# A change to a kernel

A Trainium2 kernel in raw Bass. Each change is traced through the code before it is run; then its result is given, and at the end why.

## The inputs

From the reference program:

~~~python
kernel_name = 'mk_hybrid_d1_jaxref_r4_aa5c6a'
~~~

The reference program's inputs, by name, type and shape:

~~~text
L0_attn_a_x: float32 [4, 1024, 256]
L0_attn_a_M_init: float32 [256, 256]
L0_attn_a_eta_w: float32 [256]
L0_attn_a_eta_b: float32 [1]
L0_attn_a_alpha_w: float32 [256]
L0_attn_a_alpha_b: float32 [1]
L0_attn_a_gate_w: float32 [256]
L0_attn_a_gate_b: float32 [1]
L0_attn_a_vg_w1: float32 [256, 256]
L0_attn_a_vg_w2: float32 [256, 256]
L0_attn_b_Wqkv: float32 [768, 256]
L0_attn_b_bqkv: float32 [768]
L0_attn_b_Wo: float32 [256, 256]
L0_attn_b_bo: float32 [256]
L0_ffn_gate_w: float32 [8, 256]
L0_ffn_w_gate: float32 [8, 256, 352]
L0_ffn_w_up: float32 [8, 256, 352]
L0_ffn_w_down: float32 [8, 352, 256]
L0_ffn_sw_gate: float32 [256, 352]
L0_ffn_sw_up: float32 [256, 352]
L0_ffn_sw_down: float32 [352, 256]
L0_ffn_shared_gate_w: float32 [1, 256]
~~~

## The kernel

This version passes the check below. Parts that the changes do not touch are left out, as marked.

~~~python
import concourse.bass as bass
from concourse import mybir
from contextlib import ExitStack
F32 = mybir.dt.float32
I32 = mybir.dt.int32
U32 = mybir.dt.uint32
BF16 = mybir.dt.bfloat16
ALU = mybir.AluOpType
ACT = mybir.ActivationFunctionType
AX = mybir.AxisListType
P = 128
B, S, D = 4, 1024, 256
TOKENS = B * S
NT = TOKENS // P
KD = D // P
E, TOPK, I = 8, 2, 352
# ... lines 17 to 23 left out
SRC = 6
# ... lines 25 to 35 left out
def ffn_phase(nc, tag, X, stats, ident, ones, work, W, weights_loaded, xn_d, ys, store=None):
# ... lines 37 to 39 left out
    with ctx:
        sb = lambda n, s, d=F32: ctx.enter_context(nc.sbuf_tensor(f"{tag}_{n}", s, d))
        sem = lambda n: new_semaphore(nc, sems, f"{tag}_{n}")
        GS = 4
        got = work[:, 0:GS * TOPK, :].rearrange("p (s k) d -> p s k d", k=TOPK)
        rows = iter(range(GS * TOPK, NT))
        row = lambda: work[:, next(rows), :]
# ... lines 47 to 69 left out
        both = choices()
# ... lines 71 to 95 left out
        ps = [ctx.enter_context(nc.psum_tensor(f"{tag}_ps{i}", [P, 512], F32)) for i in range(8)]
# ... lines 97 to 157 left out
        def _(pool):
# ... lines 159 to 199 left out
            if store is not None:
                out_pt, stored = store
                for t in range(0, NT, GS):
                    pool.wait_ge(got_used, t + GS)
                    pool.dma_start(out_pt[:, t:t + GS, :], X[:, t:t + GS, :]).then_inc(stored, 16)
# ... lines 205 to 252 left out
        def _(dve):
# ... lines 254 to 275 left out
            def choose(k):
# ... lines 277 to 279 left out
                nc.vector.tensor_reduce(mx[k][:, :], at, AX.X, ALU.max)
# ... lines 281 to 285 left out
                nc.vector.tensor_reduce(ix[:, :], eq[:, :, :], AX.X, ALU.min)
# ... lines 287 to 289 left out
                if k == 0:
                    nc.vector.scalar_tensor_tensor(lg2[:, :, :], pk[0][:, :, :], -3.0e38, lg[:, :, 0:E],
                                                   ALU.mult, ALU.add)
                    dve.drain().then_inc(chosen, 1)
                else:
                    nc.vector.tensor_tensor(both[:, :, :], pk[0][:, :, :], pk[1][:, :, :], ALU.add)
                    nc.vector.tensor_tensor(gap[:, :], mx[0][:, :], mx[1][:, :], ALU.subtract)
                    dve.drain().then_inc(chosen, 1)
            by_e = lambda ap: ap.rearrange("p (t e) -> p e t", e=E)
            def counts():
# ... lines 300 to 303 left out
                nc.vector.tensor_tensor_scan(flat(cum), one256[:, :], flat(tot), 0.0, ALU.mult, ALU.add)
                dve.drain()
                nc.vector.tensor_tensor(exc[:, :, :], cum[:, :, :], tot[:, :, :], ALU.subtract)
                dve.drain()
                nc.vector.tensor_tensor(cnt[:, :], cum[:, :, NT - 1], exc[:, :, 0], ALU.subtract)
                dve.drain()
                nc.vector.tensor_scalar(cnti[:, :], cnt[:, :], float(P - 1), None, ALU.add)
# ... lines 311 to 315 left out
                nc.vector.tensor_tensor_scan(bend[:, :], one256[:, 0:E], nblk[:, :], 0.0, ALU.mult, ALU.add)
                dve.drain()
                nc.vector.tensor_tensor(base[:, :], bend[:, :], nblk[:, :], ALU.subtract)
                dve.drain()
                nc.vector.scalar_tensor_tensor(base[:, :], base[:, :], float(P), exc[:, :, 0], ALU.mult, ALU.subtract)
                dve.drain()
            def positions():
                nc.vector.tensor_tensor(slot[:, :, :], exc[:, :, :],
                                        base[:, :, None].to_broadcast([P, E, NT]), ALU.add)
                dve.drain()
                nc.vector.tensor_tensor(slot[:, :, :], slot[:, :, :], by_e(psR[0]), ALU.add)
                dve.drain()
                for k in range(TOPK):
                    nc.vector.tensor_tensor(eq[:, :, :], pk[k][:, :, :], slot[:, :, :].rearrange("p e t -> p t e"), ALU.mult)
                    dve.drain()
                    nc.vector.tensor_reduce(posf[:, k * NT:(k + 1) * NT], eq[:, :, :], AX.X, ALU.add)
# ... lines 332 to 340 left out
            def one_hots(i):
                c = slice(i * PIECE, (i + 1) * PIECE)
# ... lines 343 to 353 left out
            def slots():
# ... lines 355 to 360 left out
                nc.vector.tensor_tensor(place[:, :], place[:, :], of_lane, ALU.add)
                dve.drain()
                nc.vector.tensor_tensor(place[:, :], place[:, :], empty[:, :], ALU.add)
                dve.drain()
                nc.vector.tensor_scalar(slots_i[:, :, 1], place[:, :], -float(P), None, ALU.add)
# ... lines 366 to 368 left out
            def block_experts():
# ... lines 370 to 372 left out
                nc.vector.tensor_reduce(bex[:, :], ble[:, :, :], AX.X, ALU.add)
# ... lines 374 to 382 left out
            def add_shared(n, u, t):
                dve.wait_ge(d_done, n + 1)
                nc.vector.scalar_tensor_tensor(X[:, t, :], psD[:, 0:D], sg[:, bass.ds(t, 1)], X[:, t, :],
                                               ALU.mult, ALU.add).then_inc(d_used, 1)
# ... lines 387 to 392 left out
            def combine(t, s, count):
                for k in range(TOPK):
                    for i in range(2):
                        if k == 0:
                            dve.wait_ge(got_loaded[s + i], count)
                        last = nc.vector.scalar_tensor_tensor(X[:, t + i, :], got[:, s + i, k, :],
                                                              cw[k][:, bass.ds(t + i, 1)], X[:, t + i, :],
                                                              ALU.mult, ALU.add)
# ... lines 401 to 403 left out
                if store is None:
                    for i in range(2):
                        nc.vector.bn_stats(stats[:, t + i, :], X[:, t + i, :])
# ... lines 407 to 440 left out
        def _(pe):
            def transpose_rows(bank, u):
                for k in range(KD):
                    last = nc.tensor.transpose(bank[:, k * P:(k + 1) * P], src[u][:, k * P:(k + 1) * P], ident[:, :])
# ... lines 445 to 455 left out
            pe.wait_ge(weights_loaded[0], weights_loaded[1])
# ... lines 457 to 478 left out
            def rows_in(n, b, k, loaded):
                if k == "routed":
                    pe.wait_ge(src_loaded[b], loaded)
# ... lines 482 to 486 left out
            def gate_up(n, u, e):
# ... lines 488 to 492 left out
                for half, (bank, done) in enumerate(((psG, g_done), (psU, u_done))):
                    for k in range(KD):
                        last = nc.tensor.matmul(bank[u][:, 0:I], srcT[u][:, k, :],
                                                W["gate_up"][:, k, e, half * I:(half + 1) * I],
                                                start=(k == 0), stop=(k == KD - 1))
                    last.then_inc(done, 1)
            def hidden_T(n, u):
# ... lines 500 to 502 left out
                for k in range(KI):
                    last = nc.tensor.transpose(psH[:, k * P:(k + 1) * P], hid[u][:, k * P:(k + 1) * P], ident[:, :])
# ... lines 505 to 521 left out
            def step(n, n0, u, k, i=0, known=None, more=False):
# ... lines 523 to 527 left out
                if here + 1 < NS:
                    nk = kind(here + 1)
                    loaded = None
                    if nk == "routed":
                        j = here + 1 - NA
                        loaded = i * 16 + (j // SRC + 1) * 16
                    rows_in(n + 1, buffer(here + 1, 0, nk), nk, loaded)
# ... lines 535 to 562 left out
NC = S // CHUNK
HALVES = P // CHUNK
# ... lines 565 to 567 left out
def memory_phase(nc, tag, X, x_loaded, stats, ident, ones, work, m0T, w1T, w2T, weights_loaded, rates_w, rates_b, gate_w, gate_b, later_loads):
# ... lines 569 to 571 left out
    with ctx:
# ... lines 573 to 590 left out
        half = sb("half", [P, HALVES])
# ... lines 592 to 609 left out
        ps = [ctx.enter_context(nc.psum_tensor(f"{tag}_ps{i}", [P, 512], F32)) for i in range(8)]
# ... lines 611 to 613 left out
        TB = NT // B
        consts = sem("consts"); var_done = sem("var_done"); std_done = sem("std_done")
        ss_done = sem("ss_done"); nrm_done = sem("nrm_done"); meanw_done = sem("meanw_done")
        n_ready = sem("n_ready"); T_done = sem("T_done"); xT_ready = sem("xT_ready"); mean_done = sem("mean_done")
# ... lines 618 to 631 left out
        def _(pool):
# ... lines 633 to 636 left out
            nc.gpsimd.memset(half[:, :], 0.0)
# ... lines 638 to 640 left out
            nc.gpsimd.memset(half[0:CHUNK, 0:1], 1.0 / CHUNK)
            nc.gpsimd.memset(half[CHUNK:P, 1:2], 1.0 / CHUNK)
# ... lines 643 to 657 left out
        def _(act):
            nc.scalar.preload_act_table(ACT.Sqrt)
            def scales(b):
                tiles = slice(b * TB, (b + 1) * TB)
                act.wait_ge(var_done, b + 1)
                nc.scalar.activation(rstd[:, tiles], mv[:, tiles, 1], ACT.Sqrt, bias=eps[:, :]).then_inc(std_done, 1)
                act.wait_ge(ss_done, b + 1)
                nc.scalar.sqrt(nrm[:, tiles], ss[:, tiles]).then_inc(nrm_done, 1)
# ... lines 666 to 715 left out
        def _(dve):
            nc.vector.memset(eps[:, :], EPS)
            def statistics(t):
                nc.vector.bn_stats(st[:, t, :], X[:, t, :])
            def scales(b):
                tiles = slice(b * TB, (b + 1) * TB)
# ... lines 722 to 726 left out
                nc.vector.reciprocal(rstd[:, tiles], rstd[:, tiles])
                dve.drain()
                nc.vector.tensor_tensor(ss[:, tiles], mv[:, tiles, 1], rstd[:, tiles], ALU.mult)
                dve.drain()
                nc.vector.tensor_tensor(ss[:, tiles], ss[:, tiles], rstd[:, tiles], ALU.mult)
                dve.drain()
                nc.vector.tensor_scalar(ss[:, tiles], ss[:, tiles], float(D), NORM_EPS ** 2,
                                        ALU.mult, ALU.max).then_inc(ss_done, 1)
                dve.wait_ge(nrm_done, b + 1)
                nc.vector.reciprocal(nrm[:, tiles], nrm[:, tiles])
# ... lines 737 to 739 left out
                halves = half[:, None, :].to_broadcast([P, TB, HALVES])
                nc.vector.tensor_tensor(mean_w[:, tiles, 0:HALVES], nrm[:, tiles, None].to_broadcast([P, TB, HALVES]),
                                        halves, ALU.mult)
                nc.vector.tensor_copy(mean_w[:, tiles, HALVES:], halves).then_inc(meanw_done, 1)
            def normalise(t, u):
                nc.vector.tensor_scalar(xn[u][:, :], X[:, t, :], mv[:, t, 0:1], rstd[:, bass.ds(t, 1)],
                                        ALU.subtract, ALU.mult).then_inc(n_ready, 1)
# ... lines 747 to 766 left out
            dve.wait_ge(*weights_loaded)
# ... lines 768 to 770 left out
            nc.vector.tensor_reduce(seq[:, :], ident[0:ROWS, 0:ROWS].rearrange("p (t b) -> p b t", b=B), AX.X, ALU.add)
# ... lines 772 to 783 left out
            for k in range(KD):
                means = psM[:, k * NT * 4:(k + 1) * NT * 4].rearrange("p (b i c) -> p b i c", b=B, c=2 * HALVES)
                for b in range(B):
                    nc.vector.tensor_tensor(tb(xT[:, k, :, :, CHUNK + 1])[:, b], means[:, b, :, HALVES:],
                                            tb(keys(k).rearrange("p (t b) -> p t b", b=B))[:, b], ALU.subtract)
# ... lines 789 to 791 left out
            nc.vector.tensor_tensor(kks[:, :], kk2[:, 0, :], kk2[:, 1, :], ALU.add).then_inc(kk_ready, 1)
            with dve.Fori(0, NC // 2) as tt:
                for u in range(2):
# ... lines 795 to 798 left out
                    nc.vector.tensor_reduce(ea[:, t, :], sig[u][:, :, 0:CHUNK], AX.X, ALU.add).then_inc(ea_ready, 1)
# ... lines 800 to 805 left out
            nc.vector.tensor_scalar(fl(dec), psK[:, 256 + ROWS:256 + 2 * ROWS], MIN_DECAY - 1.0, None, ALU.add)
# ... lines 807 to 809 left out
            nc.vector.tensor_scalar(fl(dec), fl(cdec), 1.0, None, ALU.add)
# ... lines 811 to 821 left out
            def step(tq, v, no_result, first=False):
# ... lines 823 to 838 left out
                for j in range(KD):
                    dve.wait_ge(h_ready, t * KD + (j + 1))
                    nc.vector.tensor_reduce(hs[:, j, :], h[q][:, j, :, c, :], AX.X, ALU.add).then_inc(hs_ready, 1)
# ... lines 842 to 844 left out
                nc.vector.tensor_tensor(e[:, :, :], psE[:, 0:KD * B].rearrange("p (k b) -> p k b", k=KD),
                                        ye[v % 2][:, :, :, 1], ALU.add)
# ... lines 847 to 852 left out
                nc.vector.tensor_tensor(prods[:, :, :], prod[:, 0, :, :], prod[:, 1, :, :], ALU.add).then_inc(prods_ready, 1)
# ... lines 854 to 857 left out
                nc.vector.tensor_tensor(n2c[:, :], n2c[:, :], t2[:, 0, :], ALU.add)
                dve.drain()
                nc.vector.tensor_tensor(n2c[:, :], n2c[:, :], t2[:, 1, :], ALU.add)
# ... lines 861 to 863 left out
                nc.vector.tensor_scalar(scl[:, :], root[:, :], 1e-6, None, ALU.add)
# ... lines 865 to 882 left out
            def statistics(tq, v):
                dve.drain()
                for i in range(2):
                    nc.vector.bn_stats(stats[:, pair_tile(tq, v, i), :], X[:, pair_tile(tq, v, i), :])
            def result(tq, v, i):
                t = pair_tile(tq, v, i)
                dve.wait_ge(f_done, tq * 8 + (v - 2) * 2 + (i + 1))
                nc.vector.tensor_tensor(X[:, t, :], X[:, t, :], psF[:, 0:D], ALU.add).then_inc(f_used, 1)
# ... lines 891 to 900 left out
        def _(pe):
            def rows_in(t, u, first=False):
                pe.wait_ge(n_ready, t + 1)
                if not first:
                    pe.wait_ge(xT_ready, t - 1)
                for k in range(KD):
                    last = nc.tensor.transpose(psT[u][:, k * P:(k + 1) * P], xn[u][:, k * P:(k + 1) * P], ident[:, :])
# ... lines 908 to 950 left out
            def result_hidden(tq, v, i):
                q = 0 if v >= 2 else 1
                b = v % 2 * 2 + i
                count = tq * 8 + (v - 2) * 2 + i
                if not (isinstance(tq, int) and tq == 0 and v == 2 and i == 0):
                    pe.wait_ge(f_used, count)
# ... lines 957 to 959 left out
            def result_outputs(tq, v, i):
# ... lines 961 to 963 left out
                for o in range(KD):
                    last = nc.tensor.matmul(psF[:, o * P:(o + 1) * P], y[q][:, o, b, :, :].rearrange("p c s -> p (c s)"),
                                            ident[:, :], start=False, stop=(o == KD - 1), skip_group_check=True)
                last.then_inc(f_done, 1)
            def step(tq, v, no_result, first=False, last_step=False):
# ... lines 969 to 1001 left out
                for o in range(KD):
                    last = nc.tensor.matmul(psE[0:ROWS, D + o * P:D + (o + 1) * P], ET[:, o, :, :].rearrange("p t b -> p (t b)"),
                                            ident[:, :], start=True, stop=True)
# ... lines 1005 to 1022 left out
                    result_outputs(NC // 4, v, i)
HEADS, HD = 16, 16
GROUP = 4
NG = HEADS // GROUP
CT = 4
CW = CT * P
# ... lines 1029 to 1038 stand in the diff
SHARE = UNITS // SLOTS
# ... lines 1040 to 1045 stand in the diff
        self.ks = [sb(f"ks{g}", [MROWS, GROUP, S], BF16) for g in range(NG)]
        self.va = [sb(f"va{g}", [P, QT, GROUP * VC]) for g in range(NG)]
        self.mx = [sb(f"mx{v}", [P, UNITS]) for v in range(2)]
        self.mxr = sb("mxr", [P, QT * GROUP])
        self.zeros = sb("zeros", [P, QT * GROUP])
        self.mx3 = sb("mx3", [P, QT, GROUP, 3], BF16)
        self.mxT = [sb(f"mxT{v}", [GROUP * 3, S], BF16) for v in range(2)]
        self.loaded = [sem(f"loaded{g}") for g in range(NG)]
        self.v_loaded = [sem(f"v_loaded{g}") for g in range(NG)]
        self.unit_done = sem("unit_done")
        self.unit_used = sem("unit_used")
        self.mx_ready = sem("mx_ready")
        self.mxT_done = sem("mxT_done")
        self.mxT_ready = sem("mxT_ready")
        self.mx_rows = [sem(f"mx_rows{g}") for g in range(NG)]
        self.rows_ready = sem("rows_ready")
def following(b, g):
# ... lines 1063 to 1078 stand in the diff
def by_columns(nc, out, stationary, moving):
    for j in range(0, P, 32):
        last = nc.tensor.matmul(out[j:j + 32, :], stationary[:, j:j + 32], moving, start=True, stop=True,
                                tile_position=(0, j), skip_group_check=True)
    return last
def maximum_products(nc, a, bank, g, v):
    q, r = divmod(v, GROUP)
    for h in range(2):
        product = by_columns(nc, bank[:, h, :], a.qs[g][0:KROWS, r, q * P:(q + 1) * P],
                             a.ks[g][0:KROWS, r, h * HALF:(h + 1) * HALF])
    return product
def maximum_reduction(nc, a, bank, g, v):
    return nc.vector.tensor_reduce(a.mx[g % 2][:, v:v + 1], bank[:, :, :].rearrange("p h k -> p (h k)"), AX.X, ALU.max)
def maximum_parts(nc, pool, a, g, found):
    pool.wait_ge(*found)
    mx = a.mx[g % 2]
    part = lambda i: a.mx3[:, :, :, i].rearrange("p q r -> p (q r)")
    nc.gpsimd.tensor_tensor(part(0), mx[:, :], a.zeros[:, :], ALU.add)
    pool.drain()
    nc.gpsimd.tensor_tensor(a.mxr[:, :], mx[:, :], part(0), ALU.subtract)
    pool.drain()
    nc.gpsimd.tensor_copy(part(1), a.mxr[:, :])
    pool.drain()
    nc.gpsimd.tensor_tensor(part(2), a.mxr[:, :], part(1), ALU.subtract).then_inc(a.mx_ready, 1)
def maxima_rows(nc, pe, a, bank, identb, b, g, v, bank_free):
# ... lines 1104 to 1106 left out
    for q in range(QT // 2):
        last = nc.tensor.matmul(bank[0:GROUP * 3, q * P:(q + 1) * P],
                                a.mx3[:, v * (QT // 2) + q, :, :].rearrange("p r c -> p (r c)"),
                                identb[:, :], start=True, stop=True)
    last.then_inc(a.mxT_done, 1)
def maxima_out(nc, act, a, bank, b, g, v):
    act.wait_ge(a.mxT_done, before(b, g, 2) + (v + 1))
    nc.scalar.copy(a.mxT[g % 2][:, v * HALF:(v + 1) * HALF], bank[0:GROUP * 3, :]).then_inc(a.mxT_ready, 1)
def place_rows(sp, a, b, g):
    sp.wait_ge(a.mxT_ready, before(b, g, 2) + 2)
    for r in range(GROUP):
        sp.dma_start(a.qs[g][KROWS:MROWS, r, :], a.mxT[g % 2][r * 3:(r + 1) * 3, :]).then_inc(a.mx_rows[g], 16)
def attention_phase(nc, tag, X, stats, ident, identb, wqk, wv, bqk, bv, bo, weights_loaded, qk_d, v_d, O):
    ctx = ExitStack()
    sems = []
    ctx.callback(release, nc, sems)
    with ctx:
# ... lines 1124 to 1132 stand in the diff
    with ctx:
        sb = lambda n, s, d=F32: ctx.enter_context(nc.sbuf_tensor(f"{tag}_{n}", s, d))
        sem = lambda n: new_semaphore(nc, sems, f"{tag}_{n}")
        xn = [sb(f"xn{j}", [P, D]) for j in range(CT)]
        xT = [sb(f"xT{u}", [P, KD, CW]) for u in range(2)]
        mv = sb("mv", [P, NT, 2]); rstd = sb("rstd", [P, NT]); eps = sb("eps", [P, 1])
        NM = 2 * KD
        parts = [[sb(f"parts{u}{m}", [P, 3, CW], BF16) for m in range(NM)] for u in range(2)]
        rest = [sb(f"rest{m}", [P, CW]) for m in range(NM)]
        vt = [[sb(f"vt{u}{j}", [P, HEADS, VC]) for j in range(CT)] for u in range(2)]
        ps = [ctx.enter_context(nc.psum_tensor(f"{tag}_ps{i}", [P, 512], F32)) for i in range(6)]
        psT, psQ, psV = ps[0:2], ps[2:4], ps[4:6]
        psS = ctx.enter_context(nc.psum_tensor(f"{tag}_psS", [P, 2, HALF], F32))
        var_done = sem("var_done"); std_done = sem("std_done")
        n_ready = sem("n_ready"); T_done = sem("T_done"); xT_ready = sem("xT_ready")
        qk_done = sem("qk_done"); hi_ready = sem("hi_ready"); rest_ready = sem("rest_ready")
        mid_ready = sem("mid_ready"); lo_ready = sem("lo_ready")
# ... lines 1150 to 1155 stand in the diff
        def early_maxima(c, i):
            first = ((c - BESIDE) * MAX_AT + i) * PER
            return early[first:first + PER] if c >= BESIDE else []
        block = ctx.enter_context(nc.Block())
        @block.sync
        def _(sp):
            for c in range(NCH):
                u = c % 2
# ... lines 1164 to 1204 stand in the diff
            act.wait_ge(var_done, 1)
            nc.scalar.activation(rstd[:, :], mv[:, :, 1], ACT.Sqrt, bias=eps[:, :]).then_inc(std_done, 1)
            def rows_out(c):
                act.wait_ge(T_done, c + 1)
                for k in range(KD):
                    last = nc.scalar.copy(xT[c % 2][:, k, :], psT[k][:, :])
# ... lines 1211 to 1217 stand in the diff
                nc.scalar.copy(parts[c % 2][m][:, 1, :], rest[m][:, :]).then_inc(mid_ready, 1)
            rows_out(0)
# ... lines 1220 to 1226 stand in the diff
                        middle(c, m - 1)
                middle(c, NM - 1)
                if c == NCH - 1:
                    for v in range(2):
                        maxima_out(nc, act, a, psT[v], 0, 0, v)
                if c + 1 < NCH:
                    rows_out(c + 1)
        @block.vector
        def _(dve):
            nc.vector.memset(eps[:, :], EPS)
            for u in range(2):
                for j in range(CT):
                    nc.vector.memset(vt[u][j][:, :, HD:VC], 1.0)
            for t in range(NT):
                nc.vector.bn_aggr(mv[:, t, :], stats[:, t, :])
# ... lines 1242 to 1245 left out
            def rows(c):
                for j in range(CT):
                    t = c * CT + j
                    nc.vector.tensor_scalar(xn[j][:, :], X[:, t, :], mv[:, t, 0:1], rstd[:, t:t + 1],
                                            ALU.subtract, ALU.mult).then_inc(n_ready, 1)
# ... lines 1251 to 1254 left out
            rows(0)
            dve.wait_ge(*weights_loaded)
            for c in range(NCH):
                u = c % 2
                if c + 1 < NCH:
                    dve.wait_ge(T_done, c + 1)
                    rows(c + 1)
                if c >= 2:
                    dve.wait_ge(v_stored[u], c // 2 * 16 * CT)
                for m in range(NM):
                    dve.wait_ge(hi_ready, c * NM + m + 1)
# ... lines 1266 to 1272 stand in the diff
                    nc.vector.tensor_tensor(vt[u][j][:, :, 0:HD],
                                            psV[j % 2][:, 0:D].rearrange("p (h d) -> p h d", d=HD),
                                            bv[:, :].rearrange("p (h d) -> p h d", d=HD), ALU.add).then_inc(v_ready, 1)
                    maxima(c, NM + j)
        @block.tensor
        def _(pe):
            def rows_in(c):
                pe.wait_ge(n_ready, c * CT + CT)
                if c:
                    pe.wait_ge(xT_ready, c)
                for k in range(KD):
                    for j in range(CT):
                        last = nc.tensor.transpose(psT[k][:, j * P:(j + 1) * P], xn[j][:, k * P:(k + 1) * P], ident[:, :])
                last.then_inc(T_done, 1)
# ... lines 1287 to 1293 stand in the diff
            rows_in(0)
            pe.wait_ge(*weights_loaded)
            for c in range(NCH):
                u = c % 2
                pe.wait_ge(xT_ready, c + 1)
                for m in range(NM):
                    if c * NM + m >= 2:
                        pe.wait_ge(rest_ready, c * NM + m - 1)
                    for k in range(KD):
                        last = nc.tensor.matmul(psQ[m % 2][:, :], wqk[:, k, m * P:(m + 1) * P], xT[u][:, k, :],
# ... lines 1304 to 1306 left out
                if c == NCH - 1:
                    for v in range(2):
                        maxima_rows(nc, pe, a, psT[v], identb, 0, 0, v, None)
                if c + 1 < NCH:
                    rows_in(c + 1)
                for j in range(CT):
                    if c * CT + j >= 2:
                        pe.wait_ge(v_ready, c * CT + j - 1)
                    for k in range(KD):
                        last = nc.tensor.matmul(psV[j % 2][:, 0:D], xT[u][:, k, j * P:(j + 1) * P], wv[:, k, :],
                                                start=(k == 0), stop=(k == KD - 1))
                    last.then_inc(v_done, 1)
                    maxima(c, NM + j)
# ... lines 1320 to 1328 left out
SUMS_T = (2, QT + 2)
def units_before(b, g, s):
    uses = lambda g, s: len(taken_along(b, g, s)[2]) + (s in SUMS_T)
    here = sum(uses(gg, x) for gg in range(g) for x in range(SLOTS)) + sum(uses(g, x) for x in range(s))
    return b * (NG * (UNITS + len(SUMS_T))) + here, here % 2
def exps_of(b, g):
    uses = []
    for s in range(SLOTS):
        uses += [(s, r) for r in range(GROUP)]
# ... lines 1338 to 1344 stand in the diff
    with ctx:
        sb = lambda n, s, d=F32: ctx.enter_context(nc.sbuf_tensor(f"{tag}_{n}", s, d))
        sem = lambda n: new_semaphore(nc, sems, f"{tag}_{n}")
        qs, ks, va, loaded, v_loaded = a.qs, a.ks, a.va, a.loaded, a.v_loaded
        mxT_ready, mx_rows = a.mxT_ready, a.mx_rows
        pt = [sb(f"pt{v}", [P, GROUP, HALF]) for v in range(2)]
        osb = [sb(f"osb{h}", [P, HALF]) for h in range(2)]
        rden = [sb(f"rden{h}", [P, QT // 2, GROUP]) for h in range(2)]
# ... lines 1353 to 1357 left out
        e_done = sem("e_done"); p_ready = sem("p_ready"); pv_done = sem("pv_done")
        o_ready = sem("o_ready")
        EARLY = 4
        exps_before = lambda b, g, s, r: before(b, g, SLOTS * GROUP) + (s * GROUP + r)
        block = ctx.enter_context(nc.Block())
        @block.sync
        def _(sp):
# ... lines 1365 to 1370 stand in the diff
                            load_one(sp, a, pb + 1, pg, n, qk_d, v_d)
                    if in_range(*following(b, g)):
                        place_rows(sp, a, *following(b, g))
        @block.gpsimd
        def _(pool):
            def parts(b, g):
# ... lines 1377 to 1382 stand in the diff
        def _(act):
            nc.scalar.preload_act_table(ACT.Exp)
            def exps(b, g, s, r, first=False):
                use = exps_of(b, g).index((s, r))
                act.wait_ge(e_done, exps_before(b, g, s, r) + 1)
                if not first:
                    act.wait_ge(pv_done, before(b, g, 2 * SLOTS) + 2 * (s - 1))
                nc.scalar.activation(pt[s % 2][:, r, :], psE[use % E_BANKS][:, :], ACT.Exp,
                                     scale=HD ** -0.5).then_inc(p_ready, 1)
            def sums_out(b, g, h):
                act.wait_ge(pv_done, before(b, g, 2 * SLOTS) + 2 * (h + 1) * QT)
                nc.scalar.copy(osb[h][:, :], psO[:, :]).then_inc(o_ready, 1)
            def slots(b, g, which, first=False, last=False):
                for s in which:
                    if s == 1 and not first:
                        sums_out(*(b, g - 1) if g else (b - 1, NG - 1), 1)
                    if s == QT + 1:
                        sums_out(b, g, 0)
                    for r in range(GROUP):
# ... lines 1402 to 1406 left out
            for b in range(B):
                for g in range(NG):
# ... lines 1409 to 1412 left out
            sums_out(B - 1, NG - 1, 1)
        @block.vector
        def _(dve):
            nc.vector.memset(psO[:, :], 0.0).then_inc(psO_cleared, 1)
            def divide(b, g, h, use, bank):
                dve.wait_ge(s_done, use + 1)
                view = psS[bank][:, 0, :].rearrange("p (t r c) -> p t r c", r=GROUP, c=32)
                nc.vector.reciprocal(rden[h][:, :, :], view[:, :, :, HD])
                dve.drain()
                tiles = bass.ds(b * QT + h * (QT // 2), QT // 2)
                nc.vector.tensor_tensor(O[:, tiles, g * GROUP * HD:(g + 1) * GROUP * HD]
                                        .rearrange("p t (r c) -> p t r c", c=HD), view[:, :, :, 0:HD],
                                        rden[h][:, :, :, None].to_broadcast([P, QT // 2, GROUP, HD]),
                                        ALU.mult).then_inc(s_used, 1)
            def slots(b, g, which, first=False):
                for s in which:
# ... lines 1429 to 1434 left out
                    if s == SUMS_T[0] and not first:
                        divide(*(b, g - 1) if g else (b - 1, NG - 1), 1, use, bank)
# ... lines 1437 to 1442 left out
            for b in range(B):
                for g in range(NG):
# ... lines 1445 to 1447 left out
            use, bank = units_before(B - 1, NG - 1, SLOTS)
            divide(B - 1, NG - 1, 1, use, bank)
        @block.tensor
        def _(pe):
            def bank_of_exps(b, g, use, first=False):
                uses = exps_of(b, g)
                if use < E_BANKS:
                    if not first:
                        pe.wait_ge(p_ready, before(b, g, SLOTS * GROUP) + (use - E_BANKS + 1))
# ... lines 1457 to 1461 left out
            def scores(b, g, s, r, first=False):
                half, kt = divmod(s, QT)
                bank = bank_of_exps(b, g, exps_of(b, g).index((s, r)), first)
                by_columns(nc, bank[:, :], ks[g][0:MROWS, r, kt * P:(kt + 1) * P],
                           qs[g][0:MROWS, r, half * HALF:(half + 1) * HALF]).then_inc(e_done, 1)
            def sums(b, g, s, part, first=False):
                half, kt = divmod(s, QT)
                if part == 0:
                    pe.wait_ge(p_ready, exps_before(b, g, s, GROUP))
                    if s == 0:
                        pe.wait_ge(v_loaded[g], b * 16 + 16)
                if kt == 0 and part == 0 and not first:
                    pe.wait_ge(o_ready, before(b, g, 2) + half)
                cols = slice(part * PV_COLS, (part + 1) * PV_COLS)
                for r in range(GROUP):
                    last = nc.tensor.matmul(psO[32 * r:32 * r + VC, cols], va[g][:, kt, r * VC:(r + 1) * VC],
                                            pt[s % 2][:, r, cols], start=(kt == 0 and part == 0), stop=(kt == QT - 1 and part == 1),
                                            tile_position=(0, 32 * r), skip_group_check=True)
                last.then_inc(pv_done, 1)
# ... lines 1481 to 1484 left out
            def sums_T(b, g, h, use, bank):
                pe.wait_ge(o_ready, before(b, g, 2) + (h + 1))
                pe.wait_ge(s_used, use - 1)
                for q in range(QT // 2):
                    last = nc.tensor.transpose(psS[bank][:, 0, q * P:(q + 1) * P], osb[h][:, q * P:(q + 1) * P], ident[:, :])
                last.then_inc(s_done, 1)
            def slots(b, g, which, first=False, last=False):
                nb, ng = following(b, g)
                pb, pg = (b, g - 1) if g else (b - 1, NG - 1)
                for s in which:
                    use, bank = units_before(b, g, s)
                    mb, mg, units = taken_along(b, g, s)
# ... lines 1497 to 1503 stand in the diff
                        elif not first:
                            sums(pb, pg, SLOTS - 1, part)
                    for part in range(2):
                        scores(b, g, s, 2 * part, first and s == 0)
                        for v in units[part:part + 1]:
                            unit(b, g, s, mg, v, use, bank, first)
                            use, bank = use + 1, 1 - bank
                        scores(b, g, s, 2 * part + 1, first and s == 0)
                        earlier_sums(part)
# ... lines 1513 to 1519 left out
                    if s in MAX_T and not last:
                        v = MAX_T.index(s)
                        maxima_rows(nc, pe, a, bank_of_exps(b, g, exps_of(b, g).index(v)), identb, nb, ng, v, None)
            pe.wait_ge(psO_cleared, 1)
            slots(0, 0, range(EARLY), first=True)
            for b in range(B):
                for g in range(NG):
# ... lines 1527 to 1530 left out
            for part in range(2):
                sums(B - 1, NG - 1, SLOTS - 1, part)
            use, bank = units_before(B - 1, NG - 1, SLOTS)
            sums_T(B - 1, NG - 1, 1, use, bank)
def out_projection_phase(nc, tag, X, stats, ident, wo, weights_loaded, O):
# ... lines 1536 to 1538 left out
    with ctx:
# ... lines 1540 to 1543 left out
        psT = [ctx.enter_context(nc.psum_tensor(f"{tag}_psT{u}", [P, 512], F32)) for u in range(2)]
# ... lines 1545 to 1548 left out
        def _(act):
# ... lines 1550 to 1552 left out
            for u in range(4):
                nc.scalar.copy(o[u][:, :], O[:, u, :]).then_inc(o_copied, 1)
            with act.Fori(0, NT // 4 - 1) as tt:
                for u in range(4):
                    rows_out(tt * 4 + u, u)
                    nc.scalar.copy(o[u][:, :], O[:, tt * 4 + (u + 4), :]).then_inc(o_copied, 1)
# ... lines 1559 to 1561 left out
        def _(dve):
            with dve.Fori(0, NT // 4) as tt:
                for u in range(4):
                    t = tt * 4 + u
                    dve.wait_ge(y_done, t + 1)
                    nc.vector.tensor_tensor(X[:, t, :], X[:, t, :], psY[u % 2][:, 0:D], ALU.add).then_inc(y_used, 1)
                    dve.wait_ge(y_used, t + 1)
                    nc.vector.bn_stats(stats[:, t, :], X[:, t, :])
        @block.tensor
        def _(pe):
            def transposes(t, u, first=False):
# ... lines 1573 to 1575 left out
                for k in range(KD):
                    last = nc.tensor.transpose(psT[u % 2][:, k * P:(k + 1) * P], o[u][:, k * P:(k + 1) * P], ident[:, :])
# ... lines 1578 to 1587 left out
            pe.wait_ge(*weights_loaded)
# ... lines 1589 to 1597 left out
def memory_moe_attention_moe_kernel(nc, x, m0T, w1T, w2T, rates_w, rates_b, gate_w, gate_b,
                                    gate_up, down_a, down_b, router, wqk, wv, wo, bqk, bv, bo, out):
    ctx = ExitStack()
    with ctx:
        def alloc(where, name, shape, dtype=F32):
            return where.enter_context(nc.sbuf_tensor(name, shape, dtype))
        X = alloc(ctx, "X", [P, NT, D])
        stats = alloc(ctx, "stats", [P, NT, 6])
        ident = alloc(ctx, "ident", [P, P]); identb = alloc(ctx, "identb", [P, P], BF16)
        ones = alloc(ctx, "ones", [P, P])
        work = alloc(ctx, "work", [P, NT, D])
        W = {"router": alloc(ctx, "W_router", [P, KD, E + 1])}
        Wqk = alloc(ctx, "Wqk", [P, KD, 2 * D]); Wv = alloc(ctx, "Wv", [P, KD, D])
# ... lines 1611 to 1618 stand in the diff
        ident_ready = sem("ident_ready"); stored = sem("stored"); wo_loaded = sem("wo_loaded")
        def load_down(sp, down, loaded):
            sp.dma_start(down[:, 0:I // P, :, :], down_a).then_inc(loaded, 16)
            sp.dma_start(down[0:I % P, I // P, :, :], down_b).then_inc(loaded, 16)
        first_half = ExitStack()
        with first_half:
# ... lines 1625 to 1630 left out
            def later_loads(sp):
# ... lines 1632 to 1635 left out
                for dst, src in ((Wqk, wqk), (Wv, wv)):
                    sp.dma_start(dst[:, :, :], src).then_inc(attention_loaded, 16)
                sp.dma_start(Bqk[:, :], bqk).then_inc(attention_loaded, 16)
                sp.dma_start(Bv[:, :], bv.to_broadcast([P, D])).then_inc(attention_loaded, 16)
                sp.dma_start(Bo[:, :], bo.to_broadcast([P, D])).then_inc(attention_loaded, 16)
            with nc.Block() as block:
                @block.sync
                def _(sp):
                    for q, loaded in enumerate(x_loaded):
                        tiles = slice(q * NT // len(x_loaded), (q + 1) * NT // len(x_loaded))
                        sp.dma_start(X[:, tiles, :], x[:, tiles, :]).then_inc(loaded, 16)
                    for dst, src in ((M0, m0T), (W1, w1T), (W2, w2T), (Rw, rates_w)):
                        sp.dma_start(dst[:, :, :], src).then_inc(memory_loaded, 16)
# ... lines 1649 to 1657 left out
                def _(pool):
                    nc.gpsimd.memset(ident[:, :], 0.0).then_inc(ident_ready, 1)
                    pool.wait_ge(ident_ready, 1)
                    nc.gpsimd.affine_select(out=ident[:, :], in_=ident[:, :], compare_op=ALU.not_equal, fill=1.0,
                                            base=0, pattern=[[-1, P]], channel_multiplier=1).then_inc(ident_ready, 1)
                    pool.wait_ge(ident_ready, 2)
                    nc.gpsimd.tensor_copy(identb[:, :], ident[:, :])
            memory_phase(nc, "mem", X, x_loaded, stats, ident, ones, work, M0, W1, W2, (memory_loaded, 16 * 7), Rw, Rb, Gw, Gb, later_loads)
            ffn_phase(nc, "moe1", X, stats, ident, ones, work, W, (moe_loaded, 16 * 4), xn_d, ys)
        attention_phase(nc, "att", X, stats, ident, identb, Wqk, Wv, Bqk, Bv, Bo, (attention_loaded, 16 * 5),
                        qk_d, v_d, work)
        second_half = ExitStack()
        with second_half:
# ... lines 1671 to 1683 left out
            out_projection_phase(nc, "out", X, stats, ident, Wo, (wo_loaded, 16), work)
            ffn_phase(nc, "moe2", X, stats, ident, ones, work, W, (experts_loaded, 16 * 3), xn_d, ys, (out, stored))
def kernel(**inputs):
    import numpy as np
    import concourse.bacc as bacc
    from concourse.bass_utils import run_bass_kernel_spmd
    a = {name: np.asarray(v) for name, v in inputs.items()}
    mem = lambda n: a["L0_attn_a_" + n]
    att = lambda n: a["L0_attn_b_" + n]
    moe = lambda n: a["L0_ffn_" + n]
# ... lines 1694 to 1699 stand in the diff
    arrays = {
        "x": mem("x").reshape(NT, P, D).transpose(1, 0, 2),
        "m0T": tiles(mem("M_init").T), "w1T": tiles(mem("vg_w1").T), "w2T": tiles(mem("vg_w2").T),
        "rates_w": tiles(np.stack([mem("eta_w"), mem("alpha_w")], 1)),
        "rates_b": np.concatenate([mem("eta_b"), mem("alpha_b")]).reshape(2, 1),
        "gate_w": mem("gate_w").reshape(KD, P).T, "gate_b": mem("gate_b").reshape(1, 1),
        "gate_up": gate_up.reshape(E + 1, KD, P, 2 * I).transpose(2, 1, 0, 3),
# ... lines 1707 to 1715 stand in the diff
    feeds, args = {}, []
    for name, v in arrays.items():
        v = np.ascontiguousarray(v)
        feeds[f"in_{name}_dram"] = v
        args.append(nc.dram_tensor(f"in_{name}_dram", v.shape, mybir.dt.from_np(v.dtype), kind="ExternalInput").ap())
    args.append(nc.dram_tensor("out_0_dram", (P, NT, D), F32, kind="ExternalOutput").ap())
    memory_moe_attention_moe_kernel(nc, *args)
    r = run_bass_kernel_spmd(nc, [feeds], core_ids=[0])
    return r.results[0]["out_0_dram"].transpose(1, 0, 2).reshape(B, S, D)
~~~

## The check

Each version is built for the chip and then run in the instruction-level simulator with its race detector on. The run must end, and the outputs must be finite and agree with the reference within bounds. A version can fail by a data race, a semaphore race, a deadlock, NaN or inf, wrong values, a read of memory that it has not written, or a refusal by the build. The simulator fills memory that was never written with NaN and refuses most reads of bytes that still belong to an earlier tile.

## Change 1, to the kernel above

~~~diff
--- before.py
+++ after.py
@@ -1029,10 +1029,11 @@
 NCH = TOKENS // CW
 QT = S // P
 HALF = 512
-Q_PARTS = [0, 0, 0, 1, 1, 2]
-K_PARTS = [0, 1, 2, 0, 1, 0]
-KROWS = len(Q_PARTS) * HD
+PARTS = 3
+PART_RUNS = [(0, PARTS, 0, 0), (3, 2, 0, 1), (5, 1, 0, 2)]
+KROWS = 6 * HD
 MROWS = KROWS + 3
+TWO_MINUS_ONES = -(1.0 + 0xBF80 / 2.0 ** 23)
 VC = HD + 1
 UNITS = QT * GROUP
 SLOTS = 2 * QT
@@ -1040,6 +1041,8 @@
 LEAD = 4
 E_BANKS = 3
 PV_COLS = HALF // 2
+def part_at(m, part):
+    return part if m < KD else PARTS - 1 - part
 class HandedOn:
     def __init__(self, sb, sem):
         self.qs = [sb(f"qs{g}", [MROWS, GROUP, S], BF16) for g in range(NG)]
@@ -1063,16 +1066,17 @@
     return (b, g + 1) if g + 1 < NG else (b + 1, 0)
 def before(b, g, n):
     return b * (NG * n) + g * n
-LOADS = 2 * len(Q_PARTS) + 1
+LOADS = 2 * len(PART_RUNS) + 1
 def load_one(sp, a, b, g, n, qk_d, v_d):
     if n == LOADS - 1:
-        sp.dma_start(a.va[g][:, :, :], v_d[b, g, :, :, :]).then_inc(a.v_loaded[g], 16)
+        sp.dma_start(a.va[g][:, :, :], v_d[b, :, :, g * GROUP * VC:(g + 1) * GROUP * VC]).then_inc(a.v_loaded[g], 16)
         return
-    w, i = divmod(n, len(Q_PARTS))
-    dst, part = (a.qs[g], Q_PARTS[i]) if w == 0 else (a.ks[g], K_PARTS[i])
-    sp.dma_start(dst[i * HD:(i + 1) * HD, :, :],
-                 qk_d[w, part, b, g * GROUP * HD:(g + 1) * GROUP * HD, :]
-                 .rearrange("(r d) t -> d r t", d=HD)).then_inc(a.loaded[g], 16)
+    w, i = divmod(n, len(PART_RUNS))
+    row, count, q_part, k_part = PART_RUNS[i]
+    part = (q_part, k_part)[w]
+    dst = (a.qs, a.ks)[w][g]
+    sp.dma_start(dst[row * HD:(row + count) * HD, :, :].rearrange("p r t -> p (r t)"),
+                 qk_d[w, b, g, part:part + count, :, :, :].rearrange("s d r t -> (s d) (r t)")).then_inc(a.loaded[g], 16)
 def load_group(sp, a, b, g, qk_d, v_d):
     for n in range(LOADS):
         load_one(sp, a, b, g, n, qk_d, v_d)
@@ -1124,9 +1128,9 @@
         sb = lambda n, s, d=F32: ctx.enter_context(nc.sbuf_tensor(f"{tag}_{n}", s, d))
         sem = lambda n: new_semaphore(nc, sems, f"{tag}_{n}")
         a = HandedOn(sb, sem)
-        qkv_phase(nc, f"{tag}_qkv", X, stats, ident, identb, wqk, wv, bqk, bv, bo, weights_loaded, a, qk_d, v_d)
-        scores_phase(nc, f"{tag}_scores", ident, identb, a, qk_d, v_d, O)
-def qkv_phase(nc, tag, X, stats, ident, identb, wqk, wv, bqk, bv, bo, weights_loaded, a, qk_d, v_d):
+        qkv_phase(nc, f"{tag}_qkv", X, stats, ident, identb, wqk, wv, bqk, bv, weights_loaded, a, qk_d, v_d)
+        scores_phase(nc, f"{tag}_scores", X, ident, identb, bo, a, qk_d, v_d, O)
+def qkv_phase(nc, tag, X, stats, ident, identb, wqk, wv, bqk, bv, weights_loaded, a, qk_d, v_d):
     ctx = ExitStack()
     sems = []
     ctx.callback(release, nc, sems)
@@ -1150,6 +1154,7 @@
         v_done = sem("v_done"); v_ready = sem("v_ready")
         parts_stored = [sem(f"parts_stored{u}") for u in range(2)]
         v_stored = [sem(f"v_stored{u}") for u in range(2)]
+        STORES = 16 * NM * P // (HD * GROUP)
         BESIDE, MAX_AT = 3, NM + CT
         early = [(0, v) for v in range(UNITS)] + [(1, v) for v in range(LEAD * SHARE)]
         PER = -(-len(early) // ((NCH - BESIDE) * MAX_AT))
@@ -1164,41 +1169,41 @@
                 b, half = divmod(c, NCH // B)
                 for m in range(NM):
                     sp.wait_ge(lo_ready, c * NM + m + 1)
-                    sp.dma_start(qk_d[m // KD, :, b, (m % KD) * P:(m % KD + 1) * P, half * CW:(half + 1) * CW]
-                                 .rearrange("s p t -> p s t"), parts[u][m][:, :, :]).then_inc(parts_stored[u], 16)
+                    for i in range(P // (HD * GROUP)):
+                        rows = slice(i * HD * GROUP, (i + 1) * HD * GROUP)
+                        sp.dma_start(qk_d[m // KD, b, m % KD * (NG // KD) + i, :, :, :, half * CW:(half + 1) * CW]
+                                     .rearrange("s d r t -> (d r) s t"), parts[u][m][rows, :, :]).then_inc(parts_stored[u], 16)
                 for j in range(CT):
                     sp.wait_ge(v_ready, c * CT + j + 1)
-                    sp.dma_start(v_d[b, :, :, half * CT + j, :].rearrange("g p c -> p g c"),
-                                 vt[u][j][:, :, :].rearrange("p (g h) c -> p g (h c)", g=NG)).then_inc(v_stored[u], 16)
+                    sp.dma_start(v_d[b, :, half * CT + j, :], vt[u][j][:, :, :].rearrange("p h c -> p (h c)")).then_inc(v_stored[u], 16)
                     if c == NCH - 1 and j == 0:
                         place_rows(sp, a, 0, 0)
                 if c == 1:
                     for v in range(2):
-                        sp.wait_ge(parts_stored[v], 16 * NM)
+                        sp.wait_ge(parts_stored[v], STORES)
                         sp.wait_ge(v_stored[v], 16 * CT)
-                if 1 <= c < 1 + NG:
-                    load_group(sp, a, 0, c - 1, qk_d, v_d)
+                    load_group(sp, a, 0, 0, qk_d, v_d)
+                if c == NCH // 2:
+                    load_group(sp, a, 0, 1, qk_d, v_d)
             for u in range(2):
-                sp.wait_ge(parts_stored[u], 16 * NM * (NCH // 2))
+                sp.wait_ge(parts_stored[u], STORES * (NCH // 2))
                 sp.wait_ge(v_stored[u], 16 * CT * (NCH // 2))
         @block.gpsimd
         def _(pool):
             nc.gpsimd.memset(a.zeros[:, :], 0.0).then_inc(a.rows_ready, 1)
             pool.wait_ge(a.rows_ready, 1)
-            for g in range(NG):
-                nc.gpsimd.memset(a.ks[g][KROWS:MROWS, :, :], -1.0).then_inc(a.rows_ready, 1)
-                pool.wait_ge(a.rows_ready, g + 2)
-            pool.wait_ge(*weights_loaded)
             for c in range(NCH):
                 if c == NCH - 1:
                     maximum_parts(nc, pool, a, 0, (a.unit_used, UNITS))
                 for m in range(NM):
                     pool.wait_ge(mid_ready, c * NM + m + 1)
-                    nc.gpsimd.tensor_tensor(parts[c % 2][m][:, 2, :], rest[m][:, :], parts[c % 2][m][:, 1, :],
+                    nc.gpsimd.tensor_tensor(parts[c % 2][m][:, part_at(m, 2), :], rest[m][:, :], parts[c % 2][m][:, 1, :],
                                             ALU.subtract).then_inc(lo_ready, 1)
-                for j in range(CT):
-                    pool.wait_ge(n_ready, c * CT + j + 1)
-                    nc.gpsimd.tensor_tensor(X[:, c * CT + j, :], X[:, c * CT + j, :], bo[:, :], ALU.add)
+                if c < NG:
+                    pairs = a.ks[c][KROWS:MROWS, :, :].rearrange("p r t -> p (r t)").bitcast(F32)
+                    pool.wait_ge(lo_ready, (c + 1) * NM)
+                    nc.gpsimd.memset(pairs, TWO_MINUS_ONES).then_inc(a.rows_ready, 1)
+                    pool.wait_ge(a.rows_ready, c + 2)
         @block.scalar
         def _(act):
             nc.scalar.preload_act_table(ACT.Sqrt)
@@ -1211,7 +1216,7 @@
                 last.then_inc(xT_ready, 1)
             def high(c, m):
                 act.wait_ge(qk_done, c * NM + m + 1)
-                nc.scalar.activation(parts[c % 2][m][:, 0, :], psQ[m % 2][:, :], ACT.Identity,
+                nc.scalar.activation(parts[c % 2][m][:, part_at(m, 0), :], psQ[m % 2][:, :], ACT.Identity,
                                      bias=bqk[:, m:m + 1]).then_inc(hi_ready, 1)
             def middle(c, m):
                 act.wait_ge(rest_ready, c * NM + m + 1)
@@ -1220,7 +1225,7 @@
             act.wait_ge(*weights_loaded)
             for c in range(NCH):
                 if c >= 2:
-                    act.wait_ge(parts_stored[c % 2], c // 2 * 16 * NM)
+                    act.wait_ge(parts_stored[c % 2], c // 2 * STORES)
                 for m in range(NM):
                     high(c, m)
                     if m:
@@ -1266,7 +1271,7 @@
                     if c:
                         dve.wait_ge(lo_ready, c * NM + m + 1 - NM)
                     nc.vector.scalar_tensor_tensor(rest[m][:, :], psQ[m % 2][:, :], bqk[:, m:m + 1],
-                                                   parts[u][m][:, 0, :], ALU.add, ALU.subtract).then_inc(rest_ready, 1)
+                                                   parts[u][m][:, part_at(m, 0), :], ALU.add, ALU.subtract).then_inc(rest_ready, 1)
                     maxima(c, m)
                 for j in range(CT):
                     dve.wait_ge(v_done, c * CT + j + 1)
@@ -1287,7 +1292,7 @@
             def maxima(c, i):
                 for g, v in early_maxima(c, i):
                     if v == 0:
-                        pe.wait_ge(a.loaded[g], 16 * 2 * len(Q_PARTS))
+                        pe.wait_ge(a.loaded[g], 16 * (LOADS - 1))
                     if (g, v) != (0, 0):
                         pe.wait_ge(a.unit_used, g * UNITS + v)
                     maximum_products(nc, a, psS, g, v).then_inc(a.unit_done, 1)
@@ -1338,7 +1343,7 @@
         if s in MAX_T and in_range(*following(b, g)):
             uses.append(MAX_T.index(s))
     return uses
-def scores_phase(nc, tag, ident, identb, a, qk_d, v_d, O):
+def scores_phase(nc, tag, X, ident, identb, bo, a, qk_d, v_d, O):
     ctx = ExitStack()
     sems = []
     ctx.callback(release, nc, sems)
@@ -1365,6 +1370,11 @@
             for b in range(B):
                 for g in range(NG):
                     pb, pg = (b, g - 1) if g else (b - 1, NG - 1)
+                    if (b, g) == (0, 0):
+                        for n in range((NG - 2) * LOADS):
+                            if n:
+                                sp.wait_ge(pv_done, 2 * n)
+                            load_one(sp, a, 0, 2 + n // LOADS, n % LOADS, qk_d, v_d)
                     if 0 <= pb < B - 1:
                         for n in range(LOADS):
                             sp.wait_ge(pv_done, before(pb, pg, 2 * SLOTS) + 2 * (SLOTS + n))
@@ -1377,6 +1387,8 @@
                 maximum_parts(nc, pool, a, following(b, g)[1], (s_used, units_before(b, g, SLOTS - LEAD)[0]))
             for b in range(B):
                 for g in range(NG):
+                    for t in range((b * NG + g) * 2, (b * NG + g) * 2 + 2):
+                        nc.gpsimd.tensor_tensor(X[:, t, :], X[:, t, :], bo[:, :], ALU.add)
                     if in_range(*following(b, g)):
                         parts(b, g)
         @block.scalar
@@ -1497,7 +1509,7 @@
                     if s == 0:
                         pe.wait_ge(mx_rows[g], b * (16 * GROUP) + 16 * GROUP)
                     if s == SLOTS - LEAD and units:
-                        pe.wait_ge(loaded[mg], mb * (16 * 12) + 16 * 12)
+                        pe.wait_ge(loaded[mg], mb * (16 * (LOADS - 1)) + 16 * (LOADS - 1))
                     def earlier_sums(part):
                         if s >= 1:
                             sums(b, g, s - 1, part, first and s == 1)
@@ -1611,8 +1623,8 @@
         Bqk = alloc(ctx, "Bqk", [P, 2 * KD]); Bv = alloc(ctx, "Bv", [P, D]); Bo = alloc(ctx, "Bo", [P, D])
         xn_d = nc.dram_tensor("normalised_rows", [TOKENS, D], F32).ap()
         ys = nc.dram_tensor("expert_rows", [ROWS_ALL + SLOTS_ALL, D], F32).ap()
-        qk_d = nc.dram_tensor("query_key_parts", [2, 3, B, D, S], BF16).ap()
-        v_d = nc.dram_tensor("values", [B, NG, P, QT, GROUP * VC], F32).ap()
+        qk_d = nc.dram_tensor("query_key_parts", [2, B, NG, PARTS, HD, GROUP, S], BF16).ap()
+        v_d = nc.dram_tensor("values", [B, P, QT, HEADS * VC], F32).ap()
         sem = lambda n: ctx.enter_context(nc.semaphore(n))
         x_loaded = [sem(f"x_loaded{q}") for q in range(B)]; memory_loaded = sem("memory_loaded"); moe_loaded = sem("moe_loaded"); experts_loaded = sem("experts_loaded")
         attention_loaded = sem("attention_loaded"); zero_ready = sem("zero_ready")
@@ -1694,6 +1706,7 @@
     tiles = lambda w: w.reshape(-1, P, w.shape[-1]).transpose(1, 0, 2)
     wqkv = att("Wqkv").reshape(HEADS, 3, HD, D)
     bqkv = att("bqkv").reshape(HEADS, 3, HD)
+    by_group = lambda v: v.reshape(NG, GROUP, *v.shape[1:])
     experts = lambda n: np.concatenate([moe("w_" + n), moe("sw_" + n)[None]])
     gate_up = np.concatenate([experts("gate"), experts("up")], axis=2)
     down = experts("down")
@@ -1707,9 +1720,9 @@
         "down_a": down[:, :I // P * P].reshape(E + 1, I // P, P, D).transpose(2, 1, 0, 3),
         "down_b": down[:, I // P * P:].transpose(1, 0, 2),
         "router": tiles(np.concatenate([moe("gate_w"), moe("shared_gate_w")]).T),
-        "wqk": tiles(wqkv[:, 0:2].transpose(3, 1, 0, 2).reshape(D, 2 * D)),
+        "wqk": tiles(by_group(wqkv[:, 0:2]).transpose(4, 2, 0, 3, 1).reshape(D, 2 * D)),
         "wv": tiles(wqkv[:, 2].transpose(2, 0, 1).reshape(D, D)), "wo": tiles(att("Wo").T),
-        "bqk": bqkv[:, 0:2].transpose(1, 0, 2).reshape(2 * KD, P).T,
+        "bqk": by_group(bqkv[:, 0:2]).transpose(2, 0, 3, 1).reshape(2 * KD, P).T,
         "bv": bqkv[:, 2].reshape(1, D), "bo": att("bo").reshape(1, D),
     }
     nc = bacc.Bacc("TRN2", target_bir_lowering=False, num_devices=1)
~~~

### Trace

1. Hunks in order:
- Constants: `PARTS`, `PART_RUNS`, `KROWS`, `TWO_MINUS_ONES`.
- `part_at` selects the part index in `parts`.
- `LOADS` and `load_one`: 7 loads per group into `qs`, `ks`, `va`.
- Signatures: `bo` leaves `qkv_phase`; `X` and `bo` enter `scores_phase`.
- `STORES` counts `parts_stored`.
- Sync stores use the new `qk_d` and `v_d` layouts; only groups 0 and 1 load in the first phase.
- Pool: `ks` rows 96:99 are filled through an F32 view, and the `X` addition leaves.
- ACT and DVE use `part_at`, and ACT's store wait uses `STORES`.
- PE load waits use `LOADS - 1`.
- Scores sync loads groups 2 and 3; scores pool adds `bo` to `X`.
- DRAM shapes and the host order of `wqk` and `bqk` change.

2. Constants. `KROWS` = 6*16 = 96 and `MROWS` = 99, equal to the old values. NCH = 8, NM = 4, QT = 8, UNITS = 32, SLOTS = 16. With `LEAD` 4, `early` covers all of group 0 and `LEAD * SHARE` = 8 units of group 1, so PER = ceil(40/40) = 1.

3. Do the six products survive the reversal? Queries store high, middle, low in 0, 1, 2; keys store low, middle, high. Run (3 parts, 0, 0) gives qh*kl, qm*km, ql*kh. Run (2, 0, 1) gives qh*km, qm*kh. Run (1, 0, 2) gives qh*kh. The old lists give the same pairs: 0-0, 0-1, 0-2, 1-0, 1-1, 2-0. Only the order of rows changes, on both sides alike.

4. Writers of the parts. For keys, ACT writes index 2, DVE subtracts index `part_at(m, 0)` = 2 after `hi_ready`, ACT writes index 1, and pool writes index 0 after `mid_ready`. Every index is written once before `lo_ready`, which the store awaits. For reuse at c=2, ACT waits for `c // 2 * STORES` before `high`. Pool's write follows through `hi_ready`, `rest_ready` and `mid_ready`, so it too comes after the store.

5. Store counts. STORES = 16*4*128//64 = 128. One chunk makes 4*2 DMAs of 16, hence 128. At c=2 the wait is 128 on set 0, at c=7 it is 384 on set 1 (chunks 1, 3, 5), and the final wait is 128*4 = 512. All DMAs of a set must land for each value, since the next chunk's stores follow ACT's wait on the same set. No partial count can satisfy a wait.

6. Channel order. The host array becomes (NG, GROUP, 2, HD, D), and `transpose(4, 2, 0, 3, 1)` gives (D, 2, NG, HD, GROUP). Column = w*256 + g*64 + d*4 + r. The bias order `(2, 0, 3, 1)` is the same. For m=3, i=1: w=1, g = 1*2+1 = 3, rows 64:128. The store destination `(d r) s t` has d stride 4S and r stride S, which merge to one dim of 64; the source is [64, 3, 512]. These agree.

7. Loads. `"s d r t -> (s d) (r t)"`: s stride is 16*4*S and d stride is 4*S, mergeable, with 4096 contiguous elements. Destination rows are 0:48, 48:80 and 80:96, with (r t) also contiguous. An SBUF DMA takes partitions from dim 0 and that dim is the partition step here. Each row's single run is far below the descriptor limit. Head r of group g is 4g+r, matching `va` and the output columns.

8. Values. `vt` flattened is 272 wide; `v_d[b, :, half*4+j, :]` is [P, 272]. The load takes columns g*68:(g+1)*68 as [P, 8, 68], which is `va`'s shape. The old layout had the same (g, r, c) order.

9. Does `TWO_MINUS_ONES` encode two bf16 -1.0 values? 0xBF80 is 49024, below 2^23. The fp32 -1 has bits 0xBF800000; adding mantissa 0x00BF80 gives 0xBF80BF80. It is exact in fp32. The view of 4096 bf16 becomes 2048 F32, starts at partition 96 and is 4-byte aligned in a row. GpSimd may write SBUF, and the output is fp32, so no cast occurs.

10. Fill timing. Pool fills `ks[c]` for c=0..3 with `rows_ready` reaching 2..5; the zeros gave 1. Loads and early products touch only rows 0:96. The scores read `0:MROWS` in the later block, after pool's own waits. Disjoint partitions close the overlap with the c=1 load.

11. First-phase loads. Group 0 loads at c=1, after waits of 128 and 64 on both sets, so the batch 0 stores have landed. Group 1 loads at c=4 from the same batch. Six increments make 96 = `16 * (LOADS - 1)`. PE needs group 0 from c=3 and group 1 at c=7. Sync at c=4 waits only for chunk-4 work, so there is no cycle. `va` is guarded by `v_loaded[g]`.

12. Could loading groups 2 and 3 late deadlock? n runs 0..13. Group 2's last q/k load, n=5, waits for `pv_done` 10. PE first waits for it at slot 12 of (0,0), when sums through slot 10 have been issued (22). Group 3 ends with n=13 waiting for 26, the sums of slots 0..12, issued by slot 13. `place_rows` for (0,1) follows, and PE waits for `mx_rows[1]` only at the next group's slot 0, by which time 30 is reachable. ACT's exponentials need no sync work for that. Order is consistent.

13. Later reloads. For (1,0), n=0 waits for 2*16 = 32, all sums of (0,0), so `qs[0]`, `ks[0]` and `va[0]` have no reader left; n=6 waits for 44. PE waits for `mb*96+96` = 192 on the second load. The first 96 was consumed by an earlier PE wait, and the (1,0) loads are issued only after PE's own `pv_done` counts, so increments do not mix.

14. Who orders `bo` and `X` once pool's `weights_loaded` wait is gone? PE, ACT and DVE each wait for 16*5 in the qkv block, which closes before the scores block. DVE's `rows` reads of `X` are in that earlier block also. In scores, t = (b*4+g)*2 and the next cover 0..31 once each. Each addition is in place on separate tiles, shapes [P, 256], on SBUF. No other engine in the printed scores code touches `X`; the next phase reads it after the block. `parts` waits only come after additions that wait for nothing.

15. Names and calls: both calls match the new signatures, and no printed line still uses `Q_PARTS`, `K_PARTS` or the old literal 12. SBUF gains no buffer; DRAM totals are unchanged.

16. Weighing: index maps, counts and ordering agree. The riskiest access is the late load of group 2 read at slot 12; `pe.wait_ge(loaded[mg], mb * (16 * (LOADS - 1)) + 16 * (LOADS - 1))` closes it. The F32 view of `ks` is next, with its bit pattern exact. The forecast is a pass, with leftover doubt in unprinted lines.

Verdict before the run: it passes the check (chance of passing: 88 in 100).

### Result

The version passed the check. It also gave the right result on a Trainium2 chip.

## Why change 1 passed

A near version failed with a data race:

~~~text
RaceCondition: Serialization hazard (Pool instruction with Q7 core 6 writing SBUF partitions 96-111 then Pool instruction with Q7 core 0 writing SBUF partitions 96-111): the earlier instruction is Pool instruction #212 and engine Pool is only synchronized with Pool instructions through #208 when the current instruction issues; two Q7 cores both reading, or both writing, the same 16 SBUF partitions at the same time can corrupt data and hang the Pool engine (seen on trn2 hardware). Make the Pool engine wait for the earlier instruction's completion before it issues the current one.
Earlier instruction:
[cut]
~~~

From that version to this one:

~~~diff
--- before.py
+++ after.py
@@ -1202,5 +1202,7 @@
                 if c < NG:
                     pairs = a.ks[c][KROWS:MROWS, :, :].rearrange("p r t -> p (r t)").bitcast(F32)
-                    nc.gpsimd.memset(pairs, TWO_MINUS_ONES)
+                    pool.wait_ge(lo_ready, (c + 1) * NM)
+                    nc.gpsimd.memset(pairs, TWO_MINUS_ONES).then_inc(a.rows_ready, 1)
+                    pool.wait_ge(a.rows_ready, c + 2)
         @block.scalar
         def _(act):
~~~

The weakest place is the Pool queue, where `memset(pairs, TWO_MINUS_ONES)` now follows the 128-partition `tensor_tensor` writes of `parts`. The memset covers partitions 96 to 98.

The message supplies the deciding rule: two Q7 cores must not both read, or both write, the same 16 partitions at once, even at different bytes. Cores count from the operand's start. In the subtraction, core 6 therefore writes 96-111, while in the memset core 0 serves that range. The Trainium skill's GPSIMD page adds that program order is no barrier between cores and says to put a wait on the producer's completion between them.

The near version lacked all three pieces. Its message names a core 6 write, then a core 0 write, with Pool synchronised only through #208 while the earlier instruction is #212. The pair is likely the chunk's last subtraction and the memset.

Here `pool.wait_ge(lo_ready, (c + 1) * NM)` requires 4, 8, 12 and 16, so all four subtractions of the chunk have completed. The increment and `pool.wait_ge(a.rows_ready, c + 2)`, at 2, 3, 4 and 5, hold the next chunk's subtractions behind the memset. A version with only one of the two waits was not run.

Before the change, the memsets stood together ahead of the loop, each followed by a `rows_ready` wait.

The trace in hindsight. The outcome was reached without the reason that matters most. Step 10 recounts `rows_ready` correctly as 2 to 5, but treats the waits as protection for the scores' reads, and closes the load overlap by disjoint partitions. It never compares the Q7 cores of the memset with those of its Pool neighbours, nor says what the `lo_ready` wait is for. Step 16 names the late group 2 load as the riskiest access instead.

Step 12 relies on the left-out body of `taken_along` for its claim that slot 12 is the first need of group 2. The pass settles for the simulator the load order, the -1.0 bit pattern and the reordered products; the chip result was right too.

To carry over. When a Pool instruction whose operand starts at a nonzero partition is moved among full-height Pool instructions, work out which Q7 core serves each 16 partitions on both sides, and look for a completion wait before it and after it, even where the bytes are disjoint.
